# A change to a kernel

A Trainium2 kernel in Tile for eight cores. Each change is traced through the code before it is run; then its result is given, and at the end why.

## The inputs

From the reference program:

~~~python
kernel_name = 'mk_prb_d2_jaxref_r8_69645a'
~~~

The reference program's inputs, by name, type and shape, before any split over the cores:

~~~text
L0_attn_x: bfloat16 [4, 256, 512]
L0_attn_Wq: bfloat16 [512, 512]
L0_attn_Wk: bfloat16 [128, 512]
L0_attn_Wv: bfloat16 [128, 512]
L0_attn_Wo: bfloat16 [512, 512]
L0_ffn_W1: bfloat16 [512, 2048]
L0_ffn_fc1_bias: bfloat16 [2048]
L0_ffn_W2: bfloat16 [2048, 512]
L0_ffn_fc2_bias: bfloat16 [512]
L1_attn_w_qkv: bfloat16 [768, 512]
L1_attn_b_qkv: bfloat16 [768]
L1_attn_w_dense: bfloat16 [512, 512]
L1_attn_b_dense: bfloat16 [512]
L1_ffn_w12: bfloat16 [1024, 512]
L1_ffn_b12: bfloat16 [1024]
L1_ffn_w3: bfloat16 [512, 512]
L1_ffn_b3: bfloat16 [512]
~~~

## The kernel

This version passes the check below. Lines that stand in the diff are not repeated here, as marked.

~~~python
import numpy as np
import ml_dtypes
import concourse.bass as bass
# ... lines 4 to 14 stand in the diff
    return {
        "L0_attn_x": (("core_a", "core_b"), None, None),
        "L0_attn_Wo": (all8, None),
        "L0_ffn_W1": (None, "hbm"),
        "L0_ffn_fc1_bias": ("hbm",),
        "L0_ffn_W2": ("hbm", None),
        "L1_attn_w_qkv": (all8, None),
        "L1_attn_w_dense": (all8, None),
        "L1_ffn_w12": (all8, None),
        "L1_ffn_w3": (all8, None),
    }
# ... lines 26 to 68 stand in the diff
    consts_np, rope_np = _tables()
    consts_d = nc.inline_tensor(consts_np, name="kconsts")
    rope_d = nc.inline_tensor(rope_np, name="krope")
    with (
        tc.sbuf_pool(name="sb", bufs=1) as sb,
        tc.sbuf_pool(name="wk", bufs=2) as wk,
        tc.psum_pool(name="big", bufs=3) as pbig,
        tc.psum_pool(name="sml", bufs=2) as psml,
        tc.manual_schedule(),
# ... lines 78 to 119 stand in the diff
    w3 = T("w3", [64, 512])
    nc.sync.dma_start(out=w3[:], in_=ins["L1_ffn_w3"][:, :])
    wd = T("wd", [64, 512])
    nc.sync.dma_start(out=wd[:], in_=ins["L1_attn_w_dense"][:, :])
# ... lines 124 to 170 stand in the diff
        gain = 2.0 / (k * k * k)
# ... lines 172 to 179 stand in the diff
            sh = c if step == 0 else 3.0 / (k * k)
            for j in range(n):
                V.tensor_scalar(t[:, j:j + 1], src[:, j:j + 1], src[:, j:j + 1], ve[:, j:j + 1], ALU.mult, ALU.mult)
            V.scalar_tensor_tensor(out, t[:], -sh, src, ALU.add, ALU.mult)
    def allgather(dst, src):
        with tc.collective(replica_groups=GROUPS, shared_outs=[dst], sems=1) as cc:
            (recv,) = cc.sems
            inc = cc.remote_dma_broadcast_einops(dst, src, remote_sem=recv, repeat="R p f -> S p R f")
            cc.wait_inc(recv, inc, acquire=[dst])
    st = T("ln_st", [128, 2, 6], F32)
    mv = T("ln_mv", [128, 2, 2], F32)
    for t in range(2):
        V.bn_stats(st[:, t, :], x_nat[:, t, :])
    for t in range(2):
        V.bn_aggr(mv[:, t, :], st[:, t, :])
    rs = T("rs", [128, 2], F32)
    rsqrt_cols(mv[:, :, 1], rs[:])
# ... lines 197 to 220 stand in the diff
        for k in range(4):
            PE.transpose(pt[:, k * 128:(k + 1) * 128], xn[:, t, k * 128:(k + 1) * 128], ident)
# ... lines 223 to 306 stand in the diff
    def AVt(n, ctx, ctxT, eng):
# ... lines 308 to 429 stand in the diff
    V.bn_aggr(mv1[:], st1[:])
    rs1 = T("rs1", [128, 1], F32)
    rsqrt_cols(mv1[:, 1:2], rs1[:])
    xn1 = T("xn1", [128, 512])
    V.tensor_scalar(xn1[:], x1[:], mv1[:, 0:1], rs1[:], ALU.subtract, ALU.mult)
    xn1T = T("xn1T", [128, 4, 128])
# ... lines 436 to 484 stand in the diff
            for gg in range(2):
                mm(pb[:, gg, :].rearrange("p (a k) -> p a k", a=4), ident,
                   tri.unsqueeze(1).to_broadcast([128, 4, 128]), True, False)
# ... lines 488 to 572 stand in the diff
        for c in range(2):
            cs = slice(c * 256, (c + 1) * 256)
            V.tensor_tensor(y[:, cs], pz[:, cs], x1b[:, cs], ALU.add)
            inc = cc.remote_dma_broadcast_einops(ya[c][:], y[:, cs], remote_sem=cc.sems[c], repeat="R p f -> S p R f")
            cc.wait_inc(cc.sems[c], inc, acquire=[ya[c][:]])
    out_v = outs[0][:].rearrange("b (h p) d -> p (b h) d", p=128)
    for c in range(2):
        (nc.sync if c == 0 else nc.scalar).dma_start(out=out_v[:, :, c * 256:(c + 1) * 256], in_=ya[c][:])
~~~

## The check

Each version is built for the chip and then run in the instruction-level simulator with its race detector on. The run must end, and the outputs must be finite and agree with the reference within bounds. A version can fail by a data race, a semaphore race, a deadlock, NaN or inf, wrong values, a read of memory that it has not written, or a refusal by the build. The simulator fills memory that was never written with NaN and refuses most reads of bytes that still belong to an earlier tile. Tile gives a tile its slot at its first write; tiles of one tag take their slots in the order in which the code first writes them, while other ready work may be reordered; a deadlock over slots is found when the kernel is built. The race detector takes semaphore waits and drains, with what follows from them, as order. Queue order serves between TensorE's matmuls and transposes, except in the row-tile case below; on another engine it does not order a compute instruction's write after an earlier compute instruction's read, whatever the distance. It also counts as data races, when nothing orders them, two engines on one PSUM bank and 32-partition quadrant, reads included; two matmuls from different row tiles of one tiling mode into one bank and quadrant; and two Pool instructions in which different Q7 cores both read or both write the same 16 partitions, the cores being counted from each operand's start partition. A wait on an engine's compute instruction covers its earlier compute instructions. Most reads of SBUF or PSUM bytes last written under another tensor's name are refused, padding included.

## Change 1, to the kernel above

~~~diff
--- before.py
+++ after.py
@@ -4,11 +4,11 @@
 from concourse import mybir
 BF = mybir.dt.bfloat16
 F32 = mybir.dt.float32
+I32 = mybir.dt.int32
 ACTF = mybir.ActivationFunctionType
 ALU = mybir.AluOpType
 AX = mybir.AxisListType
 GROUPS = [list(range(8))]
-SYNC = mybir.DependencyInfo(mybir.DependencyClass.Sync, mybir.DependencyReason.DATA)
 NEG = -1e30
 def input_shard_spec():
     all8 = ("core_a", "core_b", "hbm")
@@ -26,43 +26,16 @@
 def _tables():
     bf = ml_dtypes.bfloat16
     ident = np.eye(128, dtype=np.float32)
-    p1 = np.zeros((128, 208), np.float32)
-    def rot(base_row, col):
-        for d in range(8):
-            p1[base_row + d + 8, col + d] = -1
-            p1[base_row + d, col + d + 8] = 1
-    for i in range(4):
-        for d in range(16):
-            p1[i * 16 + d, i * 32 + d] = 1
-        rot(i * 16, i * 32 + 16)
-    for d in range(16):
-        p1[64 + d, 128 + d] = 1
-        p1[64 + d, 144 + d] = 1
-        p1[80 + d, 192 + d] = 1
-    rot(64, 160)
-    rot(64, 176)
-    e = np.zeros((128, 4), np.float32)
-    for g in range(4):
-        for i in range(4):
-            e[g * 32 + i, i] = 1
+    i = np.arange(128)
+    m = np.where(i[:, None] >= i[None, :], 0.0, NEG).astype(np.float32)
+    consts = np.concatenate([ident, m, m.T], axis=1).astype(bf)
     inv = 1.0 / (1000000.0 ** (np.arange(0, 16, 2, dtype=np.float32) / 16))
     ang = np.outer(np.arange(256, dtype=np.float32), inv.astype(np.float32))
     emb = np.concatenate([ang, ang], axis=-1)
-    cos, sin = np.cos(emb).T, np.sin(emb).T
-    rope = np.zeros((2, 128, 385), np.float32)
-    for r in range(2):
-        tok = slice(r * 128, r * 128 + 128)
-        rr = rope[r, :, 0:384].reshape(128, 3, 128)
-        for g in range(4):
-            rr[g * 32:g * 32 + 16, 0] = cos[:, tok]
-            rr[g * 32 + 16:g * 32 + 32, 0] = sin[:, tok]
-            for hlf in range(2):
-                rr[g * 32 + hlf * 16:g * 32 + hlf * 16 + 16, 1] = cos[:, tok]
-                rr[g * 32 + hlf * 16:g * 32 + hlf * 16 + 16, 2] = sin[:, tok]
-        rope[r, :, 384] = NEG if r == 0 else 0.0
-    i = np.arange(128)
-    m = np.where(i[:, None] >= i[None, :], 0.0, NEG).astype(np.float32)
-    consts = np.concatenate([ident, p1, e, m, m.T], axis=1).astype(bf)
+    sin = np.sin(emb)
+    sin[:, 0:8] *= -1.0
+    pen = np.where(np.arange(256) < 128, NEG, 0.0)[:, None]
+    rope = np.concatenate([np.cos(emb), sin, pen], axis=1).astype(bf)
     return consts, rope
 def kernel(tc, ins, outs):
     nc = tc.nc
@@ -78,42 +51,42 @@
     ):
         _kernel(tc, nc, ins, outs, consts_d, rope_d, sb, wk, pbig, psml)
 def _kernel(tc, nc, ins, outs, consts_d, rope_d, sb, wk, pbig, psml):
+    V, A, G, PE = nc.vector, nc.scalar, nc.gpsimd, nc.tensor
     def PB(dt=F32, n=512):
         return pbig.tile([128, 2, n], dt, name="pb", tag="pb")
     def PS(dt=F32, n=512):
         return psml.tile([128, n], dt, name="ps", tag="ps")
     def mm(out, lhsT, rhs, start, stop):
-        return nc.tensor.matmul(out, lhsT=lhsT, rhs=rhs, start=start, stop=stop, skip_group_check=True)
+        return PE.matmul(out, lhsT=lhsT, rhs=rhs, start=start, stop=stop, skip_group_check=True)
     def T(name, shape, dt=BF):
         return sb.tile(shape, dt, name=name)
-    V, A, G, PE = nc.vector, nc.scalar, nc.gpsimd, nc.tensor
     x_nat = T("x_nat", [128, 2, 512])
-    consts = T("consts", [128, 340])
+    consts = T("consts", [128, 128])
     wkv = T("wkv", [128, 2, 512])
     wq = T("wq", [128, 4, 512])
     x_d = ins["L0_attn_x"][:].rearrange("b t d -> (b t) d")
     nc.sync.dma_start(out=x_nat[:, 0, :], in_=x_d[0:128, :])
     nc.scalar.dma_start(out=x_nat[:, 1, :], in_=x_d[128:256, :])
-    nc.sync.dma_start(out=consts[:], in_=consts_d[:, 0:340])
+    nc.sync.dma_start(out=consts[:], in_=consts_d[:, 0:128])
     nc.scalar.dma_start(out=wkv[:, 0, :], in_=ins["L0_attn_Wk"][:, :])
-    nc.sync.dma_start(out=wq[:], in_=ins["L0_attn_Wq"][:, :].rearrange("(c p) d -> p c d", p=128))
-    nc.scalar.dma_start(out=wkv[:, 1, :], in_=ins["L0_attn_Wv"][:, :])
+    nc.sync.dma_start(out=wkv[:, 1, :], in_=ins["L0_attn_Wv"][:, :])
+    nc.scalar.dma_start(out=wq[:], in_=ins["L0_attn_Wq"][:, :].rearrange("(c p) d -> p c d", p=128))
     zero = T("zero", [128, 512])
     V.memset(zero[:], 0.0)
     scr = T("scr", [128, 8])
     A.activation(scr[:], zero[:, 0:8], ACTF.Gelu_apprx_tanh)
-    wo = T("wo", [64, 512])
-    nc.sync.dma_start(out=wo[:], in_=ins["L0_attn_Wo"][:, :])
-    w1qkv = T("w1qkv", [96, 512])
-    nc.sync.dma_start(out=w1qkv[:], in_=ins["L1_attn_w_qkv"][:, :])
-    brow = T("brow", [8, 2, 128])
     W1 = T("W1", [128, 4, 1024])
     def load_w1(c):
         nc.sync.dma_start(
             out=W1[:, :, c * 512:(c + 1) * 512],
             in_=ins["L0_ffn_W1"][:, c * 512:(c + 1) * 512].rearrange("(k p) f -> p k f", p=128))
+    brow = T("brow", [8, 2, 128])
+    nc.sync.dma_start(out=brow[:, 0, :], in_=ins["L0_ffn_fc1_bias"][:].rearrange("(t p) -> t p", p=128))
     load_w1(0)
-    nc.sync.dma_start(out=brow[:, 0, :], in_=ins["L0_ffn_fc1_bias"][:].rearrange("(t p) -> t p", p=128))
+    wo = T("wo", [64, 512])
+    nc.sync.dma_start(out=wo[:], in_=ins["L0_attn_Wo"][:, :])
+    w1qkv = T("w1qkv", [96, 512])
+    nc.sync.dma_start(out=w1qkv[:], in_=ins["L1_attn_w_qkv"][:, :])
     load_w1(1)
     w12 = T("w12", [128, 512])
     nc.sync.dma_start(out=w12[:], in_=ins["L1_ffn_w12"][:, :])
@@ -124,47 +97,41 @@
     W2 = T("W2", [128, 8, 512])
     nc.sync.dma_start(out=W2[:], in_=ins["L0_ffn_W2"][:, :].rearrange("(k p) f -> p k f", p=128))
     nc.sync.dma_start(out=brow[:, 1, :], in_=ins["L1_ffn_b12"][:].rearrange("(t p) -> t p", p=128))
-    bo = T("bo", [1, 3, 512])
+    brs = T("brs", [128, 2304])
+    e0 = T("e0", [128, 128])
+    G.memset(brs[:], 0.0)
+    V.memset(e0[:], 0.0)
+    V.memset(e0[0:1, :], 1.0)
     for j, nm in enumerate(["L0_ffn_fc2_bias", "L1_attn_b_dense", "L1_ffn_b3"]):
-        nc.sync.dma_start(out=bo[:, j, :], in_=ins[nm][:].unsqueeze(0))
-    bq8 = T("bq8", [8, 96])
-    nc.sync.dma_start(out=bq8[:], in_=ins["L1_attn_b_qkv"][:].rearrange("(g o) -> g o", o=96))
-    bqr = T("bqr", [1, 768])
-    nc.sync.dma_start(out=bqr[:], in_=ins["L1_attn_b_qkv"][:].unsqueeze(0))
+        nc.sync.dma_start(out=brs[0:1, j * 512:(j + 1) * 512], in_=ins[nm][:].unsqueeze(0))
+    nc.sync.dma_start(out=brs[0:1, 1536:2304], in_=ins["L1_attn_b_qkv"][:].unsqueeze(0))
     tris = T("tris", [128, 256])
-    nc.sync.dma_start(out=tris[:], in_=consts_d[:, 340:596])
+    nc.sync.dma_start(out=tris[:], in_=consts_d[:, 128:384])
     pid = nc.partition_id()
     r = pid % 2
     peer = (pid // 2) * 2 + (1 - r)
-    ropet = T("rope", [128, 385], F32)
-    nc.sync.dma_start(out=ropet[:], in_=rope_d[:, :, :].rearrange("r p a -> (r p) a")[bass.ds(r * 128, 128)])
-    rope = ropet[:, 0:384].rearrange("p (a t) -> p a t", a=3)
-    pen = ropet[:, 384:385]
+    rope = T("rope", [128, 33])
+    nc.sync.dma_start(out=rope[:], in_=rope_d[bass.ds(r * 128, 128), :])
     ident = consts[:, 0:128]
-    P1 = consts[0:96, 128:336]
-    E = consts[:, 336:340]
     tri = tris[:, 0:128]
     triT = tris[:, 128:256]
     def warm(n):
         pw = PS()
         for _ in range(n):
             mm(pw[:], zero[:, 0:128], zero[:], True, True)
-    warm(7)
-    ones = T("ones", [1, 128])
-    V.memset(ones[:], 1.0)
-    wkp = T("wkp", [128, 4, 8, 32])
-    V.memset(wkp[:], 0.0)
-    wqT = T("wqT", [128, 2, 4, 4, 4, 32])
-    G.memset(wqT[:], 0.0)
-    mreps, vas = [], []
-    for j in range(2):
-        m = T(f"mrep{j}", [128, 4, 32])
-        G.memset(m[:], 0.0)
-        mreps.append(m)
-        v = T(f"va{j}", [128, 2, 8, 17])
-        G.memset(v[:], 1.0)
-        vas.append(v)
-    va0, va1 = vas
+    warm(8)
+    qn = [T(f"qn{l}", [128, 2, 544]) for l in range(2)]
+    kn = [T(f"kn{l}", [128, 2, 2, 4, 32]) for l in range(2)]
+    vas = [T(f"va{l}", [128, 2, 8, 17]) for l in range(2)]
+    for l in range(2):
+        G.memset(qn[l][:], 0.0)
+        G.memset(kn[l][:], 0.0)
+        G.memset(kn[l][:, :, :, :, 16:20], 1.0)
+        G.memset(vas[l][:], 1.0)
+    def qslot(l, s):
+        return qn[l][:, s, 0:512].rearrange("p (i g d) -> p i g d", i=4, g=4)
+    def maxslot(l, s):
+        return qn[l][:, s, 16:532].rearrange("p (i x) -> p i x", x=129)[:, :, 0:128:32]
     def rsqrt_cols(var, out):
         n = out.shape[1]
         k, c = 0.703952253, 2.38924456
@@ -172,8 +139,7 @@
         ve = wk.tile([128, n], F32, name="ve")
         V.tensor_scalar(ve[:], var, 1e-5, gain * gain, ALU.add, ALU.mult)
         y = wk.tile([128, n], F32, name="ry")
-        V.tensor_scalar(y[:].bitcast(mybir.dt.int32), ve[:].bitcast(mybir.dt.int32), -0.5, float(0x5F1FFFF9),
-                        ALU.mult, ALU.add)
+        V.tensor_scalar(y[:].bitcast(I32), ve[:].bitcast(I32), -0.5, float(0x5F1FFFF9), ALU.mult, ALU.add)
         t = wk.tile([128, n], F32, name="rt")
         for step in range(2):
             src = y[:] if step == 0 else out
@@ -197,24 +163,20 @@
     xn = T("xn0", [128, 2, 512])
     for t in range(2):
         V.tensor_scalar(xn[:, t, :], x_nat[:, t, :], mv[:, t, 0:1], rs[:, t:t + 1], ALU.subtract, ALU.mult)
-    ptk = PS(BF)
-    for k in range(4):
-        PE.transpose(ptk[:, k * 128:(k + 1) * 128], wkv[:, 0, k * 128:(k + 1) * 128], ident)
-    A.copy(wkp[:, :, :, 0:16], ptk[:].rearrange("p (k g d) -> p k g d", k=4, g=8))
-    ptq = []
+    wkvT = T("wkvT", [128, 4, 256])
+    wqT = T("wqT", [128, 4, 512])
+    pt = PB(BF)
+    for j in range(2):
+        for k in range(4):
+            PE.transpose(pt[:, j, k * 128:(k + 1) * 128], wkv[:, j, k * 128:(k + 1) * 128], ident)
+    A.copy(wkvT[:].rearrange("p k (j o) -> p j k o", j=2), pt[:].rearrange("p j (k o) -> p j k o", k=4))
     for kk in range(2):
         pt = PB(BF)
         for k2 in range(2):
             for c in range(4):
                 k = kk * 2 + k2
                 PE.transpose(pt[:, k2, c * 128:(c + 1) * 128], wq[:, c, k * 128:(k + 1) * 128], ident)
-        ptq.append(pt)
-    def wq_copy(eng, s):
-        for kk in range(2):
-            for k2 in range(2):
-                eng(wqT[:, s, kk * 2 + k2, :, :, 0:16].rearrange("p i g d -> p g i d"),
-                    ptq[kk][:, k2, s * 256:(s + 1) * 256].rearrange("p (g i d) -> p g i d", g=4, i=4))
-    wq_copy(A.copy, 0)
+        A.copy(wqT[:, kk * 2:kk * 2 + 2, :], pt[:])
     xnT = T("xnT", [128, 4, 2, 128])
     for t in range(2):
         pt = PS(BF)
@@ -223,84 +185,95 @@
         slot = r if t == 0 else 1 - r
         V.tensor_copy(xnT[:, :, bass.ds(slot, 1), :].rearrange("p k a t -> p k (a t)"),
                       pt[:].rearrange("p (k t) -> p k t", k=4))
-    send1 = T("send1", [128, 1088])
-    every1 = T("every1", [128, 8, 1088])
-    wvT = T("wvT", [128, 4, 128])
-    pt = PB()
+    va0, va1 = vas
+    pq = PS()
     for k in range(4):
-        mm(pt[:, k // 2, (k % 2) * 208:(k % 2 + 1) * 208], w1qkv[:, k * 128:(k + 1) * 128], P1, True, True)
-    kT0 = T("kT0", [128, 2, 256])
-    ps = PS()
-    for s in range(2):
-        for k in range(4):
-            mm(ps[:, s * 256:(s + 1) * 256], wkp[:, k, 4 * s:4 * s + 4, :].rearrange("p g d -> p (g d)"),
-               xnT[:, k, :, :].rearrange("p t c -> p (t c)"), k == 0, k == 3)
-    A.copy(kT0[:].rearrange("p s t -> p (s t)"), ps[:])
-    V.tensor_copy(send1[:, 256:1088].rearrange("p (a f) -> p a f", a=2), pt[:, :, 0:416])
-    qT0 = [T(f"qT0_{s}", [128, 4, 128]) for s in range(2)]
-    def qproj0(s, eng):
+        mm(pq[:], xnT[:, k, 0, :], wqT[:, k, :], k == 0, k == 3)
+    pkv = PB()
+    for t in range(2):
+        for k in range(4):
+            mm(pkv[:, t, 0:256], xnT[:, k, t, :], wkvT[:, k, :], k == 0, k == 3)
+    def q_evac(eng, s):
+        eng(qslot(0, s)[:, :, :, 0:16].rearrange("p i g d -> p g i d"),
+            pq[:, s * 256:(s + 1) * 256].rearrange("p (g i d) -> p g i d", g=4, i=4))
+    q_evac(V.tensor_copy, 0)
+    A.copy(kn[0][:, :, :, :, 0:16].rearrange("p t s g d -> p t (s g) d"),
+           pkv[:, :, 0:128].rearrange("p t (g d) -> p t g d", g=8))
+    q_evac(A.copy, 1)
+    A.copy(va0[:, :, :, 0:16], pkv[:, :, 128:256].rearrange("p t (g d) -> p t g d", g=8))
+    def q_T(l, s, eng, ii=range(4)):
+        n = len(ii)
+        pt = PS(BF, n * 128)
+        for a, i in enumerate(ii):
+            PE.transpose(pt[:, a * 128:(a + 1) * 128], qn[l][:, s, i * 128:(i + 1) * 128], ident)
+        q = wk.tile([128, n, 128], BF, name="qT", tag=f"qT{n}", bufs=4)
+        eng(q[:], pt[:].rearrange("p (i t) -> p i t", i=n))
+        return q
+    def k_T(l, slots, dst, eng):
+        pt = PS(BF, len(slots) * 256)
+        for a, t in enumerate(slots):
+            for s in range(2):
+                c = (a * 2 + s) * 128
+                PE.transpose(pt[:, c:c + 128], kn[l][:, t, s].rearrange("p g d -> p (g d)"), ident)
+        eng(dst, pt[:].rearrange("p (a s t) -> p a s t", a=len(slots), s=2))
+    kT0 = T("kT0", [128, 2, 2, 128])
+    bcf = T("bcf", [128, 8], F32)
+    hT = T("hT", [128, 8, 256])
+    def ffn_up(c):
         ps = PS()
-        for i in range(4):
+        for a in range(2):
             for k in range(4):
-                mm(ps[:, i * 128:(i + 1) * 128], wqT[:, s, k, i, :, :].rearrange("p g d -> p (g d)"),
-                   xnT[:, k, 0, :], k == 0, k == 3)
-        eng(qT0[s][:].rearrange("p i t -> p (i t)"), ps[:])
-    qproj0(0, A.copy)
-    wq_copy(V.tensor_copy, 1)
-    pt = PB(BF)
-    for k in range(4):
-        PE.transpose(pt[:, 0, k * 64:(k + 1) * 64], wo[:, k * 128:(k + 1) * 128], ident[0:64, 0:64])
-    for k in range(4):
-        PE.transpose(pt[:, 1, k * 128:(k + 1) * 128], wkv[:, 1, k * 128:(k + 1) * 128], ident)
-    V.tensor_copy(send1[:, 0:256], pt[:, 0, 0:256])
-    allgather(every1[:], send1[:])
-    A.copy(wvT[:], pt[:, 1, :].rearrange("p (k o) -> p k o", k=4))
-    def vproj0():
-        ps = PS()
-        for t in range(2):
-            for k in range(4):
-                mm(ps[:, t * 128:(t + 1) * 128], xnT[:, k, t, :], wvT[:, k, :], k == 0, k == 3)
-        A.copy(va0[:, :, :, 0:16], ps[:, 0:256].rearrange("p (t g d) -> p t g d", t=2, g=8))
-    def M_t(s):
-        pt = PS(BF, 128)
-        PE.transpose(pt[:], mreps[s][:].rearrange("p a b -> p (a b)"), ident)
-        return pt
-    def M_c(pt, gp):
-        MT = wk.tile([128, 128], BF, name="MT", bufs=4)
-        V.tensor_copy(MT[64 * gp:64 * gp + 64, :], pt[64 * gp:64 * gp + 64, :])
-        return MT
-    def scores_T(PT, MT, kT, qT, gp, kt, scale, mask, bias):
-        pb = PB()
-        for gg in range(2):
-            g = gp * 2 + gg
-            if mask is not None:
-                mm(pb[:, gg, :].rearrange("p (a q) -> p a q", a=4), ident,
-                   mask.unsqueeze(1).to_broadcast([128, 4, 128]), True, False)
-        for gg in range(2):
-            g = gp * 2 + gg
-            mm(pb[:, gg, :], kT(g), qT[32 * g:32 * g + 32, :, :].rearrange("p i q -> p (i q)"), mask is None, False)
-        for i in range(4):
-            for gg in range(2):
-                g = gp * 2 + gg
-                mm(pb[:, gg, i * 128:(i + 1) * 128],
-                   E[32 * g:32 * g + 32, i:i + 1].to_broadcast([32, 128]), MT[32 * g:32 * g + 32, :], False, i == 3)
-        if bias is None:
-            A.activation(PT[:, kt, gp * 2:gp * 2 + 2, :], pb[:], ACTF.Exp, scale=scale)
-        else:
-            A.activation(PT[:, kt, gp * 2:gp * 2 + 2, :], pb[:], ACTF.Exp, scale=scale, bias=bias)
-    def AV(s, gp, PT, va, ctx, ctxT):
+                mm(ps[:, a * 256:(a + 1) * 256], W1[:, k, (2 * c + a) * 128:(2 * c + a + 1) * 128],
+                   xnT[:, k, :, :].rearrange("p t c -> p (t c)"), k == 0, k == 3)
+        for a in range(2):
+            A.activation(hT[:, 2 * c + a, :], ps[:, a * 256:(a + 1) * 256], ACTF.Gelu_apprx_tanh,
+                         bias=bcf[:, 2 * c + a:2 * c + a + 1])
+    qT0 = [q_T(0, 0, V.tensor_copy)]
+    k_T(0, (0, 1), kT0[:], V.tensor_copy)
+    ps = PS(BF)
+    PE.transpose(ps[:, 0:8], brow[0:8, 0, :], ident[0:8, 0:8])
+    A.copy(bcf[:], ps[:, 0:8])
+    wop = T("wop", [64, 512])
+    G.tensor_copy(wop[:].rearrange("p (s a g e) -> p s a g e", s=2, a=2, g=4),
+                  wo[:].rearrange("p (s g a e) -> p s a g e", s=2, a=2, g=4))
+    send1 = T("send1", [128, 640])
+    every1 = T("every1", [128, 8, 640])
+    send2 = T("send2", [128, 1024])
+    every2 = T("every2", [128, 8, 1024])
+    def prep1():
+        pt = PB(BF, 320)
+        for k in range(4):
+            c = (k % 2) * 160
+            PE.transpose(pt[:, k // 2, c:c + 64], wop[:, k * 128:(k + 1) * 128], ident[0:64, 0:64])
+            PE.transpose(pt[:, k // 2, c + 64:c + 160], w1qkv[:, k * 128:(k + 1) * 128], ident[0:96, 0:96])
+        V.tensor_copy(send1[:].rearrange("p (a f) -> p a f", a=2), pt[:])
+        allgather(every1[:], send1[:])
+    def prep2():
+        pt = PB(BF)
+        for k in range(4):
+            PE.transpose(pt[:, 0, k * 128:(k + 1) * 128], w12[:, k * 128:(k + 1) * 128], ident)
+        for k in range(4):
+            PE.transpose(pt[:, 1, k * 64:(k + 1) * 64], w3[:, k * 128:(k + 1) * 128], ident[0:64, 0:64])
+        for k in range(4):
+            PE.transpose(pt[:, 1, 256 + k * 64:256 + (k + 1) * 64], wd[:, k * 128:(k + 1) * 128], ident[0:64, 0:64])
+        V.tensor_copy(send2[:].rearrange("p (a f) -> p a f", a=2), pt[:])
+        allgather(every2[:], send2[:])
+    ysend = T("ysend", [128, 512])
+    every_y = T("every_y", [128, 8, 512])
+    xb = T("xb", [128, 512], F32)
+    def ffn_down(ps, col, a0, a1, bias):
+        if bias is not None and a0 == 0:
+            mm(ps[:], e0[:], bias, True, False)
+        for a in range(a0, a1):
+            mm(ps[:], hT[:, a, col:col + 128], W2[:, a, :], a == 0 and bias is None, a == 7)
+    def AV(PT, va, s, heads, ctx, n, perm):
         po = PS()
-        for gg in range(2):
-            for i in range(4):
-                h = gg * 4 + i
-                g = gp * 2 + gg
-                for kt in range(2):
-                    mm(po[:, h * 17:(h + 1) * 17], PT[:, kt, g, i * 128:(i + 1) * 128], va[:, kt, s * 4 + g, :],
-                       kt == 0, kt == 1)
+        for h, (g, i) in enumerate(heads):
+            for kt in range(2):
+                mm(po[:, h * 17:(h + 1) * 17], PT(kt, g, i), va[:, kt, s * 4 + g, :], kt == 0, kt == 1)
         pov = po[:, 0:136].rearrange("p (h d) -> p h d", d=17)
         rz = wk.tile([128, 8], F32, name="rz")
         V.reciprocal(rz[:].unsqueeze(2), pov[:, :, 16:17])
-        n = s * 2 + gp
         V.tensor_tensor(
             ctx[:, n * 128:(n + 1) * 128].rearrange("p (h d) -> p h d", d=16), pov[:, :, 0:16],
             rz[:].unsqueeze(2).to_broadcast([128, 8, 16]), ALU.mult)
@@ -308,122 +281,90 @@
         pt = PS(BF, 128)
         PE.transpose(pt[:], ctx[:, n * 128:(n + 1) * 128], ident)
         eng(ctxT[:, n, :], pt[:])
-    hT = T("hT", [128, 8, 256])
-    ysend = T("ysend", [128, 512])
-    every_y = T("every_y", [128, 8, 512])
-    xb = T("xb", [128, 512], F32)
-    send2 = T("send2", [128, 1024])
-    every2 = T("every2", [128, 8, 1024])
-    bst = T("bst", [128, 6, 2])
-    def ffn_up(c):
-        ps = PS()
-        mm(ps[:].rearrange("p (a t) -> p a t", a=2), brow[:, 0, :],
-           ident[0:8, 2 * c:2 * c + 2].unsqueeze(2).to_broadcast([8, 2, 256]), True, False)
-        for a in range(2):
-            for k in range(4):
-                mm(ps[:, a * 256:(a + 1) * 256], W1[:, k, (2 * c + a) * 128:(2 * c + a + 1) * 128],
-                   xnT[:, k, :, :].rearrange("p t c -> p (t c)"), False, k == 3)
-        A.activation(hT[:, 2 * c:2 * c + 2, :].rearrange("p a t -> p (a t)"), ps[:], ACTF.Gelu_apprx_tanh)
-    def ffn_down(ps, col, a0, a1, bias):
-        if bias is not None and a0 == 0:
-            mm(ps[:], ones[:], bias, True, False)
-        for a in range(a0, a1):
-            mm(ps[:], hT[:, a, col:col + 128], W2[:, a, :], a == 0 and bias is None, a == 7)
-    def prep2(eng):
-        pt = PB(BF)
-        for k in range(4):
-            PE.transpose(pt[:, 0, k * 128:(k + 1) * 128], w12[:, k * 128:(k + 1) * 128], ident)
-        for k in range(4):
-            PE.transpose(pt[:, 1, k * 64:(k + 1) * 64], w3[:, k * 128:(k + 1) * 128], ident[0:64, 0:64])
-        for k in range(4):
-            PE.transpose(pt[:, 1, 256 + k * 64:256 + (k + 1) * 64], wd[:, k * 128:(k + 1) * 128], ident[0:64, 0:64])
-        eng(send2[:].rearrange("p (a f) -> p a f", a=2), pt[:])
-    def prep_bias():
-        bqT = T("bqT", [96, 8])
-        ps = PS(BF)
-        PE.transpose(ps[0:96, 0:8], bq8[:], ident[0:8, 0:8])
-        A.copy(bqT[:], ps[0:96, 0:8])
-        ps = PS()
-        for g in range(4):
-            for j in range(6):
-                mm(ps[32 * g:32 * g + 32, 2 * j:2 * j + 2], P1[:, j * 32:j * 32 + 32], bqT[:, g:8:4], True, True)
-        A.copy(bst[:].rearrange("p a b -> p (a b)"), ps[:, 0:12])
+    def outproj(ps, ctxT, every, ks):
+        for k in ks:
+            mm(ps[:], ctxT[:, k, :], every(k), k == 0, k == 3)
     ctx0, ctxT0 = T("ctx0", [128, 512]), T("ctxT0", [128, 4, 128])
-    PT0 = [T(f"PT0_{s}", [128, 2, 4, 512]) for s in range(2)]
-    def S0(s, gp, ip):
+    PT0 = [T(f"PT0_{n}", [128, 4, 2, 256]) for n in range(4)]
+    def S0(n, gp):
+        s, ip = n // 2, n % 2
         pb = PB()
         for ii in range(2):
             for gg in range(2):
                 g = gp * 2 + gg
                 mm(pb[:, gg, ii * 256:(ii + 1) * 256], qT0[s][32 * g:32 * g + 32, ip * 2 + ii, :],
-                   kT0[32 * g:32 * g + 32, s, :], True, True)
+                   kT0[32 * g:32 * g + 32, :, s, :], True, True)
         V.tensor_reduce(
-            mreps[s][:, gp * 2:gp * 2 + 2, ip * 2:ip * 2 + 2],
+            maxslot(0, s)[:, ip * 2:ip * 2 + 2, gp * 2:gp * 2 + 2].rearrange("p i g -> p g i"),
             pb[:].rearrange("p g (i k) -> p g i k", i=2), AX.X, ALU.max, negate=True)
-    def T0(s, gp, kt, MT):
-        scores_T(PT0[s], MT, lambda g: kT0[32 * g:32 * g + 32, s, kt * 128:(kt + 1) * 128], qT0[s], gp, kt, 0.25,
-                 None, None)
-    def outproj(ps, ctxT, every, c0, ks):
-        for k in ks:
-            mm(ps[:], ctxT[:, k, :], every[:, :, c0 + k * 64:c0 + (k + 1) * 64], k == 0, k == 3)
-    S0(0, 0, 0)
-    S0(0, 0, 1)
-    qproj0(1, A.copy)
-    S0(0, 1, 0)
+    def M0(n):
+        s, ip = n // 2, n % 2
+        return q_T(0, s, V.tensor_copy, range(ip * 2, ip * 2 + 2))
+    def T0(n, gp, qa):
+        s = n // 2
+        pb = PB()
+        for kt in range(2):
+            for gg in range(2):
+                g = gp * 2 + gg
+                mm(pb[:, gg, kt * 256:(kt + 1) * 256], kT0[32 * g:32 * g + 32, kt, s, :],
+                   qa[32 * g:32 * g + 32, :, :].rearrange("p i q -> p (i q)"), True, True)
+        A.activation(PT0[n][:, gp * 2:gp * 2 + 2, :, :].rearrange("p g k q -> p g (k q)"), pb[:], ACTF.Exp, scale=0.25)
+    def AV0(n):
+        AV(lambda kt, g, ii: PT0[n][:, g, kt, ii * 128:(ii + 1) * 128], va0, n // 2,
+           [(g, ii) for g in range(4) for ii in range(2)], ctx0, n, True)
     ffn_up(0)
-    pm = M_t(0)
-    m0 = M_c(pm, 0)
+    S0(0, 0)
+    S0(0, 1)
+    prep1()
     ffn_up(1)
-    S0(0, 1, 1)
+    qT0.append(q_T(0, 1, V.tensor_copy))
+    S0(1, 0)
+    q0 = M0(0)
     ffn_up(2)
+    S0(1, 1)
     ffn_up(3)
-    S0(1, 0, 0)
-    pm = M_t(0)
-    m1 = M_c(pm, 1)
-    vproj0()
-    T0(0, 0, 0, m0)
-    T0(0, 0, 1, m0)
-    S0(1, 0, 1)
+    S0(2, 0)
+    q1 = M0(1)
+    prep2()
+    T0(0, 0, q0)
+    T0(0, 1, q0)
+    S0(2, 1)
     py = PS()
     ffn_down(py, 128, 0, 8, None)
     V.tensor_copy(ysend[:], py[:])
     allgather(every_y[:], ysend[:])
-    T0(0, 1, 0, m1)
-    pm = M_t(1)
-    m2 = M_c(pm, 0)
-    T0(0, 1, 1, m1)
-    S0(1, 1, 0)
-    prep2(V.tensor_copy)
-    allgather(every2[:], send2[:])
-    T0(1, 0, 0, m2)
-    AV(0, 0, PT0[0], va0, ctx0, ctxT0)
-    S0(1, 1, 1)
-    T0(1, 0, 1, m2)
+    T0(1, 0, q1)
+    T0(1, 1, q1)
+    S0(3, 0)
+    q2 = M0(2)
+    AV0(0)
+    T0(2, 0, q2)
+    S0(3, 1)
+    T0(2, 1, q2)
     py = PS()
-    ffn_down(py, 0, 0, 8, bo[:, 0, :])
+    ffn_down(py, 0, 0, 8, brs[:, 0:512])
     V.tensor_tensor(xb[:], py[:], x_nat[:, bass.ds(r, 1), :].rearrange("p a f -> p (a f)"), ALU.add)
-    pm = M_t(1)
-    m3 = M_c(pm, 1)
-    T0(1, 1, 0, m3)
     AVt(0, ctx0, ctxT0, V.tensor_copy)
-    AV(0, 1, PT0[0], va0, ctx0, ctxT0)
-    T0(1, 1, 1, m3)
+    q3 = M0(3)
+    T0(3, 0, q3)
+    AV0(1)
+    T0(3, 1, q3)
     AVt(1, ctx0, ctxT0, V.tensor_copy)
-    AV(1, 0, PT0[1], va0, ctx0, ctxT0)
-    prep_bias()
+    AV0(2)
     xb2 = T("xb2", [128, 512], F32)
     V.tensor_tensor(xb2[:], xb[:], every_y[:, bass.ds(peer, 1), :].rearrange("p a f -> p (a f)"), ALU.add)
     AVt(2, ctx0, ctxT0, V.tensor_copy)
-    AV(1, 1, PT0[1], va0, ctx0, ctxT0)
+    AV0(3)
     py = PS()
-    for _ in range(3):
+    for _ in range(2):
         mm(py[:], zero[:, 0:128], zero[:], True, True)
-    outproj(py, ctxT0, every1, 0, (0, 1, 2))
+    woT = lambda k: every1[:, :, k * 160:k * 160 + 64]
+    outproj(py, ctxT0, woT, (0, 1, 2))
     AVt(3, ctx0, ctxT0, V.tensor_copy)
-    outproj(py, ctxT0, every1, 0, (3,))
+    outproj(py, ctxT0, woT, (3,))
     x1 = T("x1", [128, 512], F32)
     V.tensor_tensor(x1[:], py[:], xb2[:], ALU.add)
-    warm(18)
+    warm(16)
     st1 = T("ln_st1", [128, 6], F32)
     mv1 = T("ln_mv1", [128, 2], F32)
     V.bn_stats(st1[:], x1[:])
@@ -436,49 +377,46 @@
     pt = PS(BF)
     for k in range(4):
         PE.transpose(pt[:, k * 128:(k + 1) * 128], xn1[:, k * 128:(k + 1) * 128], ident)
-    A.copy(xn1T[:], pt[:].rearrange("p (k t) -> p k t", k=4))
-    e1 = every1[:, :, 256:1088].rearrange("p s (k o) -> p s k o", k=4)
-    kvs = T("kvs", [128, 384])
-    every_kv = T("every_kv", [128, 8, 384])
-    ps = PS()
-    mm(ps[:].rearrange("p (a t) -> p a t", a=4), ident,
-       bst[:, 4:6, :].rearrange("p a b -> p (a b)").unsqueeze(2).to_broadcast([128, 4, 128]), True, False)
-    for a in range(2):
-        for s in range(2):
-            for k in range(4):
-                for g in range(4):
-                    mm(ps[32 * g:32 * g + 32, (a * 2 + s) * 128:(a * 2 + s + 1) * 128],
-                       e1[:, 4 * s + g, k, 128 + a * 32:160 + a * 32], xn1T[:, k, :], False, k == 3)
-    psv = PS()
-    mm(psv[:, 0:128].rearrange("p (g d) -> p g d", g=8), ones[:],
-       bqr[:].rearrange("p (g o) -> p g o", o=96)[:, :, 80:96], True, False)
-    for k in range(4):
-        mm(psv[:, 0:128], xn1T[:, k, :], e1[:, :, k, 192:208], False, k == 3)
-    kr = T("kr", [128, 2, 2, 128], F32)
-    V.tensor_tensor(kr[:], ps[:].rearrange("p (a s t) -> p a s t", a=2, s=2),
-                    rope[:, 1:3, :].unsqueeze(2).to_broadcast([128, 2, 2, 128]), ALU.mult)
-    V.tensor_tensor(kvs[:, 0:256].rearrange("p (s t) -> p s t", s=2), kr[:, 0], kr[:, 1], ALU.add)
-    A.copy(kvs[:, 256:384], psv[:, 0:128])
+    V.tensor_copy(xn1T[:], pt[:].rearrange("p (k t) -> p k t", k=4))
+    qkv = T("qkv", [128, 2, 4, 6, 16])
+    kvs = T("kvs", [128, 256])
+    every_kv = T("every_kv", [128, 8, 256])
+    pb = PB(F32, 512)
+    for s in range(2):
+        mm(pb[:, s, 0:384], e0[:], brs[:, 1536 + s * 384:1536 + (s + 1) * 384], True, False)
+    for s in range(2):
+        for k in range(4):
+            mm(pb[:, s, 0:384], xn1T[:, k, :], every1[:, 4 * s:4 * s + 4, k * 160 + 64:k * 160 + 160], False, k == 3)
+    for s in range(2):
+        (A.copy if s == 0 else V.tensor_copy)(
+            qkv[:, s].rearrange("p g a d -> p (g a d)"), pb[:, s, 0:384])
+    def rope_to(dst, src, shape, name):
+        a, b = shape
+        cos = rope[:, 0:16].unsqueeze(1).unsqueeze(1).to_broadcast([128, a, b, 16])
+        t1 = wk.tile([128, a, b, 16], BF, name=name + "1")
+        t2 = wk.tile([128, a, b, 16], BF, name=name + "2")
+        V.tensor_tensor(t1[:], src, cos, ALU.mult)
+        for hlf in range(2):
+            sin = rope[:, 16 + hlf * 8:24 + hlf * 8].unsqueeze(1).unsqueeze(1).to_broadcast([128, a, b, 8])
+            V.tensor_tensor(t2[:, :, :, hlf * 8:hlf * 8 + 8], src[:, :, :, 8 - hlf * 8:16 - hlf * 8], sin, ALU.mult)
+        V.tensor_tensor(dst, t1[:], t2[:], ALU.add)
+    rope_to(kvs[:, 0:128].rearrange("p (s g d) -> p s g d", s=2, g=4), qkv[:, :, :, 4, :], (2, 4), "rk")
+    A.copy(kvs[:, 128:256].rearrange("p (s g d) -> p s g d", s=2, g=4), qkv[:, :, :, 5, :])
     allgather(every_kv[:], kvs[:])
     x1b = T("x1b", [128, 512], F32)
-    G.tensor_copy(va1[:, 0, :, 0:16], kvs[:, 256:384].rearrange("p (g d) -> p g d", g=8))
-    qT1 = [T(f"qT1_{s}", [128, 4, 128]) for s in range(2)]
-    def qproj1(s):
-        ps = PS()
-        mm(ps[:].rearrange("p (a t) -> p a t", a=4), ident,
-           bst[:, 0:4, s].unsqueeze(2).to_broadcast([128, 4, 128]), True, False)
-        for i in range(4):
-            for k in range(4):
-                for g in range(4):
-                    mm(ps[32 * g:32 * g + 32, i * 128:(i + 1) * 128], e1[:, 4 * s + g, k, i * 32:i * 32 + 32],
-                       xn1T[:, k, :], False, k == 3)
-        V.tensor_tensor(qT1[s][:], ps[:].rearrange("p (i t) -> p i t", i=4),
-                        rope[:, 0:1, :].to_broadcast([128, 4, 128]), ALU.mult)
-    kTo = T("kTo", [128, 2, 128])
+    A.copy(kn[1][:, 0, :, :, 0:16], kvs[:, 0:128].rearrange("p (s g d) -> p s g d", s=2, g=4))
+    G.tensor_copy(va1[:, 0, :, 0:16], kvs[:, 128:256].rearrange("p (g d) -> p g d", g=8))
+    kT1 = T("kT1", [128, 2, 2, 128])
+    qT1 = []
+    for s in range(2):
+        rope_to(qslot(1, s)[:, :, :, 0:16].rearrange("p i g d -> p g i d"), qkv[:, s, :, 0:4, :], (4, 4), "rq")
+    k_T(1, (0,), kT1[:, 0:1], A.copy)
+    qT1.append(q_T(1, 0, A.copy))
+    qT1.append(q_T(1, 1, A.copy))
     mx = T("mx", [128, 2, 2, 4, 4], F32)
-    def kt1(s, slot):
-        src = kvs[:, s * 128:(s + 1) * 128] if slot == 0 else kTo[:, s, :]
-        return lambda g: src[32 * g:32 * g + 32, :]
+    penf = T("penf", [128, 1], F32)
+    G.tensor_copy(penf[:], rope[:, 32:33])
+    pen = penf[:]
     def S1(s, gp, slot):
         pb = PB()
         if slot == 0:
@@ -488,85 +426,100 @@
         for i in range(4):
             for gg in range(2):
                 g = gp * 2 + gg
-                mm(pb[:, gg, i * 128:(i + 1) * 128], qT1[s][32 * g:32 * g + 32, i, :], kt1(s, slot)(g), slot == 1, True)
+                mm(pb[:, gg, i * 128:(i + 1) * 128], qT1[s][32 * g:32 * g + 32, i, :],
+                   kT1[32 * g:32 * g + 32, slot, s, :], slot == 1, True)
         V.tensor_reduce(mx[:, s, slot, gp * 2:gp * 2 + 2, :], pb[:].rearrange("p g (i k) -> p g i k", i=4),
                         AX.X, ALU.max, negate=True)
-    def S1max(s, gp):
-        V.scalar_tensor_tensor(mreps[s][:, gp * 2:gp * 2 + 2, 0:4], mx[:, s, 1, gp * 2:gp * 2 + 2, :], pen,
-                               mx[:, s, 0, gp * 2:gp * 2 + 2, :], ALU.subtract, ALU.min)
-    def T1(s, gp, slot, MT):
-        scores_T(PT0[s], MT, kt1(s, slot), qT1[s], gp, slot, 1.0 / 16, triT if slot == 0 else None,
-                 None if slot == 0 else pen)
-    qproj1(0)
-    S1(0, 0, 0)
-    S1(0, 1, 0)
-    qproj1(1)
-    S1(1, 0, 0)
-    S1(1, 1, 0)
-    V.tensor_copy(kTo[:].rearrange("p s t -> p (s t)"),
-                  every_kv[:, bass.ds(peer, 1), 0:256].rearrange("p c t -> p (c t)"))
-    G.tensor_copy(va1[:, 1, :, 0:16],
-                  every_kv[:, bass.ds(peer, 1), 256:384].rearrange("p c (g d) -> p (c g) d", g=8))
-    ctx1, ctxT1 = T("ctx1", [128, 512]), T("ctxT1", [128, 4, 128])
+    def S1max(s):
+        V.scalar_tensor_tensor(maxslot(1, s), mx[:, s, 1].rearrange("p g i -> p i g"), pen,
+                               mx[:, s, 0].rearrange("p g i -> p i g"), ALU.subtract, ALU.min)
+    PT1 = [T(f"PT1_{s}", [128, 2, 4, 512]) for s in range(2)]
+    def T1(s, gp, slot, qa):
+        pb = PB()
+        if slot == 0:
+            for gg in range(2):
+                mm(pb[:, gg, :].rearrange("p (a q) -> p a q", a=4), ident,
+                   triT.unsqueeze(1).to_broadcast([128, 4, 128]), True, False)
+        for gg in range(2):
+            g = gp * 2 + gg
+            mm(pb[:, gg, :], kT1[32 * g:32 * g + 32, slot, s, :],
+               qa[32 * g:32 * g + 32, :, :].rearrange("p i q -> p (i q)"), slot == 1, True)
+        if slot == 0:
+            A.activation(PT1[s][:, slot, gp * 2:gp * 2 + 2, :], pb[:], ACTF.Exp, scale=1.0 / 16)
+        else:
+            A.activation(PT1[s][:, slot, gp * 2:gp * 2 + 2, :], pb[:], ACTF.Exp, scale=1.0 / 16, bias=pen)
+    def AV1(n):
+        s, gp = n // 2, n % 2
+        AV(lambda kt, g, i: PT1[s][:, kt, g, i * 128:(i + 1) * 128], va1, s,
+           [(gp * 2 + gg, i) for gg in range(2) for i in range(4)], ctx1, n, False)
     e12 = every2[:, :, 0:512].rearrange("p s (k o) -> p s k o", k=4)
+    b12 = T("b12", [128, 8])
     pgs = []
     def ffn1_up(half):
         pg = PS()
-        mm(pg[:].rearrange("p (a t) -> p a t", a=4), brow[:, 1, :],
-           ident[0:8, half * 4:half * 4 + 4].unsqueeze(2).to_broadcast([8, 4, 128]), True, False)
+        mm(pg[:].rearrange("p (a t) -> p a t", a=4), ident,
+           b12[:, half * 4:half * 4 + 4].unsqueeze(2).to_broadcast([128, 4, 128]), True, False)
         for a in range(4):
             for k in range(4):
                 mm(pg[:, a * 128:(a + 1) * 128], e12[:, half * 4 + a, k, :], xn1T[:, k, :], False, k == 3)
         pgs.append(pg)
+    S1(0, 0, 0)
+    S1(0, 1, 0)
+    S1(1, 0, 0)
+    ps = PS(BF)
+    PE.transpose(ps[:, 0:8], brow[0:8, 1, :], ident[0:8, 0:8])
+    A.copy(b12[:], ps[:, 0:8])
     ffn1_up(0)
     th = T("th", [128, 512], F32)
     A.activation(th[:], pgs[0][:], ACTF.Tanh, scale=0.5)
+    S1(1, 1, 0)
+    A.copy(kn[1][:, 1, :, :, 0:16],
+           every_kv[:, bass.ds(peer, 1), 0:128].rearrange("p c (s g d) -> p (c s) g d", s=2, g=4))
+    G.tensor_copy(va1[:, 1, :, 0:16],
+                  every_kv[:, bass.ds(peer, 1), 128:256].rearrange("p c (g d) -> p (c g) d", g=8))
+    k_T(1, (1,), kT1[:, 1:2], A.copy)
+    ffn1_up(1)
+    ctx1, ctxT1 = T("ctx1", [128, 512]), T("ctxT1", [128, 4, 128])
+    u = T("u", [128, 512], F32)
+    x4T = T("x4T", [128, 4, 128])
+    V.scalar_tensor_tensor(u[:], th[:], 1.0, pgs[0][:], ALU.add, ALU.mult)
     S1(0, 0, 1)
-    ffn1_up(1)
-    u = T("u", [128, 512], F32)
-    V.scalar_tensor_tensor(u[:], th[:], 1.0, pgs[0][:], ALU.add, ALU.mult)
-    S1max(0, 0)
+    V.scalar_tensor_tensor(x4T[:].rearrange("p a t -> p (a t)"), u[:], 0.5, pgs[1][:], ALU.mult, ALU.mult)
     S1(0, 1, 1)
-    x4T = T("x4T", [128, 4, 128])
-    V.scalar_tensor_tensor(x4T[:].rearrange("p a t -> p (a t)"), u[:], 0.5, pgs[1][:], ALU.mult, ALU.mult)
-    S1max(0, 1)
-    pm = M_t(0)
-    m0 = M_c(pm, 0)
-    m1 = M_c(pm, 1)
+    S1max(0)
+    q0 = q_T(1, 0, V.tensor_copy)
+    T1(0, 0, 0, q0)
+    T1(0, 0, 1, q0)
     S1(1, 0, 1)
-    S1max(1, 0)
-    T1(0, 0, 0, m0)
-    T1(0, 0, 1, m0)
+    T1(0, 1, 0, q0)
     S1(1, 1, 1)
-    S1max(1, 1)
-    pm = M_t(1)
-    m2 = M_c(pm, 0)
-    m3 = M_c(pm, 1)
-    T1(0, 1, 0, m1)
+    S1max(1)
     pz = PS()
-    mm(pz[:], ones[:], bo[:, 1, :], True, False)
-    mm(pz[:], ones[:], bo[:, 2, :], False, False)
+    mm(pz[:], e0[:], brs[:, 512:1024], True, False)
+    mm(pz[:], e0[:], brs[:, 1024:1536], False, False)
     for k in range(4):
         mm(pz[:], x4T[:, k, :], every2[:, :, 512 + k * 64:512 + (k + 1) * 64], False, k == 3)
+    T1(0, 1, 1, q0)
+    q1 = q_T(1, 1, V.tensor_copy)
     V.tensor_tensor(x1b[:], pz[:], x1[:], ALU.add)
-    T1(0, 1, 1, m1)
-    AV(0, 0, PT0[0], va1, ctx1, ctxT1)
-    T1(1, 0, 0, m2)
+    T1(1, 0, 0, q1)
+    AV1(0)
+    T1(1, 0, 1, q1)
     AVt(0, ctx1, ctxT1, V.tensor_copy)
-    T1(1, 0, 1, m2)
-    AV(0, 1, PT0[0], va1, ctx1, ctxT1)
-    T1(1, 1, 0, m3)
+    T1(1, 1, 0, q1)
+    AV1(1)
+    T1(1, 1, 1, q1)
     AVt(1, ctx1, ctxT1, V.tensor_copy)
-    T1(1, 1, 1, m3)
-    AV(1, 0, PT0[1], va1, ctx1, ctxT1)
+    AV1(2)
     AVt(2, ctx1, ctxT1, V.tensor_copy)
-    AV(1, 1, PT0[1], va1, ctx1, ctxT1)
+    AV1(3)
     pz = PS()
     for _ in range(2):
         mm(pz[:], zero[:, 0:128], zero[:], True, True)
-    outproj(pz, ctxT1, every2, 768, (0, 1, 2))
+    wdT = lambda k: every2[:, :, 768 + k * 64:768 + (k + 1) * 64]
+    outproj(pz, ctxT1, wdT, (0, 1, 2))
     AVt(3, ctx1, ctxT1, V.tensor_copy)
-    outproj(pz, ctxT1, every2, 768, (3,))
+    outproj(pz, ctxT1, wdT, (3,))
     y = T("y", [128, 512])
     ya = [T(f"ya{c}", [128, 8, 256]) for c in range(2)]
     with tc.collective(replica_groups=GROUPS, shared_outs=[ya[0][:], ya[1][:]], sems=2) as cc:
~~~

### Trace

1. Hunks in order.
 - Constants: `SYNC` goes, `I32` comes. `consts` becomes ident|m|m.T (384 columns) and `rope` becomes bf16 [256, 33].
 - Loads: `consts` shrinks to 128 columns; some DMAs change queue or order. `brs`, `e0` replace `bo`, `bqr`, `bq8`, `ones`.
 - `qn`, `kn` replace `wkp`, `wqT` padding and `mreps`; `qslot`, `maxslot` index `qn`.
 - Layer 0: projections come out token-major, then `q_T`/`k_T` transpose. The fc1 bias moves to `bcf`, `wop` permutes `wo`, and `send1` shrinks to 640.
 - `S0`, `M0`, `T0`, `AV0` are reordered over four `PT0` tiles.
 - Layer 1: one qkv projection, `rope_to`, `kvs` of 256, `kT1`, `PT1`, `b12`.

2. Names. `P1`, `E`, `ones`, `bo`, `bst`, `kt1`, `M_t` and `SYNC` have no remaining printed use. `woT` and `wdT` match `every(k)` in `outproj`. The unused `perm` in `AV` is harmless.

3. `brs`/`e0`. `G.memset(brs[:], 0.0)` fills all 128 rows, then DMAs write row 0 at 0, 512, 1024 and 1536:2304, which is 2304 columns. `e0` is zero except row 0. So `mm(ps, e0, bias)` yields row 0 broadcast to every output partition, with no unwritten operand. The memset and the DMA overlap under one tile name, which gives a tracked write-after-write.

4. `maxslot`: does 16:532 with x=129 land where intended? The width is 516 = 4·129 and the end, 532, is within 544. Element (i,g) sits at 16+129i+32g.
 - i=0, g=0 gives 16. i=1, g=2 gives 209 = 128+64+17. i=3, g=3 gives 499 = 384+96+19.
 - Each is block i, group g, feature 16+i. `kn` holds ones at features 16:20 and q is zero on the other three, so the product adds exactly one minus-max.
 Both tensors are memset whole first; features 20:32 are zero.

5. Does the first score pass see a max? `q_T(0, 0, ...)` is written before any `S0`, so it reads zeros there. The later reduce by VectorE into `qn` follows that TensorE read through a tracked dependency.
 - `M0(0)` covers blocks 0,1 and follows `S0(0,0)` and `S0(0,1)`. `M0(1)` follows `S0(1,1)`, `M0(2)` follows `S0(2,1)`, `M0(3)` follows `S0(3,1)`.
 - `S0(2,·)` uses `qT0[1]`, appended earlier. Every maximum is present before its transpose.

6. Tag `qT4`, bufs 4: writes are (0,0), (0,1), (1,0), (1,1), then q0 and q1 of layer 1. The fifth reuses the slot of `qT0[0]`, last read in `S0(1,1)`; the sixth that of `qT0[1]`, last read in `S0(3,1)`. Both reads lie well before. `qT2` has exactly four uses.

7. Banks and row tiles. In `S0`, `pb[:, gg, ...]` with K=32 at 32g puts only row tile g=2gp+gg into bank gg; both ii share it. `T0` is the same. `T1` slot 0 first writes the mask with K=128, then one K=32 tile with `start` False onto the same bank. That is a different tiling mode, so it is no conflict between row tiles of one mode. Groups that share a bank in `ffn_up` and `AV` are finished one after the other, so a later start clears no open group.

8. `prep1`: `PB(BF, 320)` is 1280 bytes, one bank. Columns per half are (k%2)·160, then 64 and 96, filling 320. Row starts are all 0, and heights 64 and 96 are not two row tiles of one mode. These bf16 transposes do not accumulate. `send1` is fully written.

9. Two readers of one bank: `q_evac(V.tensor_copy, 0)` and `q_evac(A.copy, 1)` both read `pq`. Could they collide? Tile serialises any same-bank pair of two engines within one tensor, so they are ordered. The layer 1 evacuation has A on bank 0 and V on bank 1 of `pb`. For `pgs[0]`, `th` by A precedes `u` by V through data.

10. PSUM slots (`ps`, bufs 2). The tight stretch is `pg0`, then the `k_T(1, (1,), ...)` tile, then `pg1`, while `u` still has to read `pg0`. The `k_T` tile is released by its A copy, so `pg1` takes that slot. Even if it had to await `pg0`, the reader `u` needs only `th` and `pg0`, not `pg1`. Next, `q_T(1,0)` needs a slot after `x4T` has read `pg1`; that is written earlier. `pz` plus the `q_T(1,1)` tile fill two slots, and `x1b` then frees `pz`. `py` plus the `AVt(3)` tile likewise. No cycle is found.

11. Head order. In `AV0(n)` heads run (g,ii), so a ctx chunk n=(s,a) holds columns (g, ii, d). `wop` maps `(s g a e)` to `s a g e` with e=32=(ii,d), so chunk k=2s+a lists g, ii, d. These agree. In layer 1, `AV1` lists gg, i per (s,gp), the natural order for the unpermuted `wd`.
 The `wop` copy has four free dims, and the `kn` memset nominally four. The Trainium skill's SBUF page describes an operand as a start address plus step/count pairs in a 4-D layout with partitions counted apart. Four pairs fit.

12. Layer 1 projection. The gathered row 4s+g supplies 96 columns at k·160+64, so `pb[:, s, 0:384]` is (g, 6, 16); the bias slice 1536+384s has the same order. Indices 0:4 are q, 4 is k, 5 is v.

13. `rope_to`: `sin[:, 0:8] *= -1.0`. For hlf=0, t2[0:8] = src[8:16]·(−sin); for hlf=1, t2[8:16] = src[0:8]·sin. That is the rotation the removed `rot` encoded. Operands have three free dims, as the removed `kr` product had. The table is now bf16: relative error of a few thousandths on scores scaled by 1/16, the size of the rounding q and k already have.

14. Mask and peer. `pen` is −1e30 for rows below 128 (r=0); `penf` is F32, written by Pool before `S1max`. For r=0, `mx1 − pen` is huge and min keeps `mx0`; exp with bias −1e30 gives 0. There is no inf−inf. `kn[1]` slot 1 and `va1` slot 1 are filled from `every_kv` at `peer` before `k_T(1, (1,))`; the ones survive because only 0:16 is overwritten.

15. Biases. `bcf[p,t]` from the 8×128 transpose equals bias[128t+p], applied per chunk 2c+a. `b12` through ident broadcast gives column half·4+a. `brow` row 1 is DMA-written before its transpose. `qkv` is whole before `rope_to`.

16. Collectives. All cores issue every1, every2, every_y, every_kv, ya in that order, each with its own semaphores and with send tiles written first. Space: `PT1` adds 16 KiB and `brs` 4.5 KiB; `every1` loses 7 KiB, and the large tiles stay far below 208 KiB.

17. Weighing: no fault was met. The riskiest new access is the strided `maxslot` write into `qn`, closed by the index check on `qn[l][:, s, 16:532]` and the preceding memset. Residual doubt is the four-dim Pool operands and bf16 rope accuracy. The forecast is that it passes.

Verdict before the run: it passes the check (chance of passing: 83 in 100).

### Result

The version passed the check.

## Why change 1 passed

A near version deadlocked:

~~~text
concourse.bass_interp.DeadlockException: Deadlock detected!
Tile ps_856 (needed by I-857, InstMatmult from kernel.py::208) is waiting for a slot of tag 'ps' (without tag= or offset=, a tile's tag is its name) of pool 'sml' (bufs=2); all of that tag's slots are held by ps_775, ps_813.
If the tiles on a line above must be live at the same time, raise bufs= for their tag or give some of them another tag.
Core 0, ins I-858, InstMatmult from kernel.py::208 deadlocked waiting for instruction I-857, InstMatmult from kernel.py::208 to start in instruction I-858
[cut]
~~~

From that version to this one:

~~~diff
--- before.py
+++ after.py
@@ -483,13 +483,13 @@
     u = T("u", [128, 512], F32)
     x4T = T("x4T", [128, 4, 128])
+    V.scalar_tensor_tensor(u[:], th[:], 1.0, pgs[0][:], ALU.add, ALU.mult)
     S1(0, 0, 1)
+    V.scalar_tensor_tensor(x4T[:].rearrange("p a t -> p (a t)"), u[:], 0.5, pgs[1][:], ALU.mult, ALU.mult)
     S1(0, 1, 1)
     S1max(0)
     q0 = q_T(1, 0, V.tensor_copy)
-    V.scalar_tensor_tensor(u[:], th[:], 1.0, pgs[0][:], ALU.add, ALU.mult)
     T1(0, 0, 0, q0)
     T1(0, 0, 1, q0)
     S1(1, 0, 1)
-    V.scalar_tensor_tensor(x4T[:].rearrange("p a t -> p (a t)"), u[:], 0.5, pgs[1][:], ALU.mult, ALU.mult)
     T1(0, 1, 0, q0)
     S1(1, 1, 1)
~~~

The weakest place is tag `ps` of pool `sml`, `bufs=2`, around `q0 = q_T(1, 0, V.tensor_copy)`. After `ffn1_up(1)` both slots hold the tiles in `pgs`, and `q_T` opens a third `ps` tile (the `S1` tiles use `pb`). The passing version writes both last readers first: `u` reads `pgs[0]`, then `x4T` reads `pgs[1]`. Neither depends on `q0`, so a slot frees.

The near version placed `u` after `q_T` and `x4T` later still. Its message says a new `ps` tile, ps_856, waits while ps_775 and ps_813 hold both slots. It places I-857 and I-858 at line 208, which by the hunk header `+185,95` is the `PE.transpose` in `q_T`. In code order the only `ps` tiles still awaiting a reader there are the two in `pgs`, so those are the two holders. The cycle is then: the transpose needs a slot, the slot needs `u`, and `u` stands on VectorE behind `q_T`'s `V.tensor_copy`, which needs the transpose.

The deciding rule is the message's, a tile waits while its tag's slots are all held, together with `tc.manual_schedule()`, under which each engine keeps the order written in the code, so the order of readers comes from the code. Moving `u` alone was not run. The build found the deadlock, so no program reached a chip.

The trace in hindsight. Step 10 decided it: it named the `ps` stretch where `pg0` and `pg1` are both live, and placed `x4T`'s read of `pg1` before `q_T(1,0)`. It credits `x4T`, while the earlier `u` already frees a slot; both are written first, so its conclusion stands. The offsets 209 and 499, the 1280 bytes of `PB(BF, 320)`, and 16, 4.5 and 7 KiB recount correctly. The pass settles the four-dim Pool operands and the bf16 rope table's accuracy for this check only, not on the chip. No closing step rested on left-out lines.

To carry over. Under `tc.manual_schedule()`, when a two-slot PSUM tag holds two tiles and a helper opens a third, check that a last reader of a held tile is written before that helper, especially when the reader shares the engine of the helper's evacuation.
